# A change to a kernel

A Trainium2 kernel in Tile for eight cores. Each change is traced through the code before it is run; then its result is given, and at the end why.

## The inputs

From the reference program:

~~~python
kernel_name = 'mk_prb_d1_jaxref_r4_a6d52a'
~~~

The reference program's inputs, by name, type and shape, before any split over the cores:

~~~text
L0_attn_x: bfloat16 [1, 4096, 256]
L0_attn_Wq: bfloat16 [256, 256]
L0_attn_bq: bfloat16 [256]
L0_attn_Wk: bfloat16 [256, 256]
L0_attn_bk: bfloat16 [256]
L0_attn_Wv: bfloat16 [256, 256]
L0_attn_bv: bfloat16 [256]
L0_attn_Wo: bfloat16 [256, 256]
L0_attn_bo: bfloat16 [256]
L0_attn_gamma: bfloat16 [256]
L0_attn_beta: bfloat16 [256]
L0_attn_W1: bfloat16 [256, 1024]
L0_attn_b1: bfloat16 [1024]
L0_attn_W2: bfloat16 [1024, 256]
L0_attn_b2: bfloat16 [256]
L0_ffn_gate_w: bfloat16 [8, 256]
L0_ffn_gate_b: bfloat16 [8]
L0_ffn_up_w: bfloat16 [8, 816, 256]
L0_ffn_up_b: bfloat16 [8, 816]
L0_ffn_gp_w: bfloat16 [8, 816, 256]
L0_ffn_gp_b: bfloat16 [8, 816]
L0_ffn_down_w: bfloat16 [8, 256, 816]
L0_ffn_down_b: bfloat16 [8, 256]
~~~

## The kernel

This version passes the check below.

~~~python
import concourse.bass as bass
from concourse import mybir
from concourse.dve_ops import TENSOR_MUL_SAT
FP = mybir.dt.float32
BF = mybir.dt.bfloat16
I32 = mybir.dt.int32
I16 = mybir.dt.int16
U32 = mybir.dt.uint32
ACT = mybir.ActivationFunctionType
ALU = mybir.AluOpType
AX = mybir.AxisListType
ENG = mybir.EngineType
NEG = -1e30
BIG = 3.0e38
def input_shard_spec():
    return {}
def kernel(tc, ins, outs):
    nc = tc.nc
    x = ins["L0_attn_x"][0]
    out = outs[0][0]
    D, T, E, F, FF = 256, 512, 8, 816, 1024
    scale = 32.0 ** -0.5
    why = "the core index is in range(8)"
    with tc.sbuf_pool(name="const", bufs=1) as cp, \
         tc.sbuf_pool(name="work", bufs=2) as wp, \
         tc.psum_pool(name="psS", bufs=2) as psS, \
         tc.psum_pool(name="psA", bufs=2) as psA, \
         tc.psum_pool(name="psM", bufs=4) as psM:
        def ps(pool=psM):
            return pool.tile([128, 512], FP, name="mm", tag="mm")
        def psb(pool=psM):
            return pool.tile([128, 1024], BF, name="mmb", tag="mm")
        ident = cp.tile([128, 128], BF, name="ident")
        nc.gpsimd.memset(ident[:], 0.0)
        nc.gpsimd.affine_select(out=ident[:], in_=ident[:], compare_op=ALU.not_equal, fill=1.0,
                                base=0, pattern=[[-1, 128]], channel_multiplier=1)
        mhalf = cp.tile([128, 8], FP, name="mhalf")
        nc.gpsimd.memset(mhalf[:], -0.5)
        pid_s = nc.sync.partition_id()
        own = cp.tile([128, 4, D], BF, name="x_own")
        halo = cp.tile([128, D], BF, name="x_halo")
        lstart = nc.s_assert_within(pid_s * T - (pid_s > 0) * 64, 0, 4032, skip_runtime_bounds_check_because=why)
        rstart = nc.s_assert_within(pid_s * T + T - (pid_s > 6) * 64, 0, 4032, skip_runtime_bounds_check_because=why)
        nc.sync.dma_start(out=own[:], in_=x[bass.ds(pid_s * T, T), :].rearrange("(t p) d -> p t d", p=128))
        nc.sync.dma_start(out=halo[0:64, :], in_=x[bass.ds(lstart, 64), :])
        nc.sync.dma_start(out=halo[64:128, :], in_=x[bass.ds(rstart, 64), :])
        W = {}
        def load_w(n):
            W[n] = cp.tile([128, 2, D], BF, name=n)
            nc.sync.dma_start(out=W[n][:], in_=ins["L0_attn_" + n][:, :].rearrange("(k p) n -> p k n", p=128))
        for n in ("Wk", "Wq", "Wv"):
            load_w(n)
        w1 = cp.tile([128, 2, FF], BF, name="w1")
        w2 = cp.tile([128, 8, D], BF, name="w2")
        two = "(a b) -> a b"
        RQ, RK, RV, RGW, NA = 0, 2, 4, 6, 22
        rowa = cp.tile([NA, 128], BF, name="rowa")
        for at, n, src in ((RGW, 16, ins["L0_ffn_gate_w"][:, :].rearrange("e (k b) -> (e k) b", b=128)),
                           (RK, 2, ins["L0_attn_bk"][:].rearrange(two, b=128)),
                           (RQ, 2, ins["L0_attn_bq"][:].rearrange(two, b=128)),
                           (RV, 2, ins["L0_attn_bv"][:].rearrange(two, b=128))):
            nc.scalar.dma_start(out=rowa[at:at + n, :], in_=src)
        gbb = cp.tile([128, 1, E], BF, name="gbb")
        nc.scalar.dma_start(out=gbb[:, 0, :], in_=ins["L0_ffn_gate_b"][None, :].broadcast_to([128, E]))
        gT, uT, dT = [], [], []
        dL = cp.tile([128, E, D], BF, name="dL")
        for e in range(E):
            g = cp.tile([128, 2, F], BF, name=f"gT{e}")
            u = cp.tile([128, 2, F], BF, name=f"uT{e}")
            d = cp.tile([128, 6, D], BF, name=f"dT{e}")
            nc.sync.dma_start_transpose(out=g[:], in_=ins["L0_ffn_gp_w"][e])
            nc.sync.dma_start_transpose(out=u[:], in_=ins["L0_ffn_up_w"][e])
            if e == 0:
                load_w("Wo")
                nc.sync.dma_start_transpose(out=dL[:].rearrange("p e d -> p (e d)").rearrange("p (o n) -> p o n", o=1),
                                            in_=ins["L0_ffn_down_w"][:, :, 688:816].rearrange("e d f -> (e d) f"))
            nc.sync.dma_start_transpose(out=d[:], in_=ins["L0_ffn_down_w"][e][:, 0:768])
            gT.append(g); uT.append(u); dT.append(d)
            if e == 1:
                nc.sync.dma_start(out=w1[:], in_=ins["L0_attn_W1"][:, :].rearrange("(k p) n -> p k n", p=128))
                nc.sync.dma_start(out=w2[:], in_=ins["L0_attn_W2"][:, :].rearrange("(k p) n -> p k n", p=128))
        wq, wk, wv, wo = W["Wq"], W["Wk"], W["Wv"], W["Wo"]
        def down_w(e, m, k):
            return dT[e][:, m, k * 128:(k + 1) * 128] if m < 6 else dL[:, e, k * 128:(k + 1) * 128]
        ones = cp.tile([128, 128], BF, name="ones")
        nc.vector.memset(ones[:], 1.0)
        zero = cp.tile([128, 128], BF, name="zero")
        nc.vector.memset(zero[:], 0.0)
        tri = cp.tile([128, 128], BF, name="tri")
        nc.vector.memset(tri[:], 1.0)
        masks = cp.tile([128, 3, 256], BF, name="masks")
        nc.vector.memset(masks[:], 0.0)
        tab = cp.tile([128, 9, 64], BF, name="tab")
        nc.vector.memset(tab[:], 0.0)
        nc.vector.memset(tab[:, 0, :], NEG)
        nc.vector.memset(tab[:, 8, :], NEG)
        last = cp.tile([128, 1], FP, name="last")
        nc.vector.memset(last[:], 1.0)
        nc.vector.memset(last[0:80, :], 0.0)
        pid_v = nc.gpsimd.partition_id()
        for i in range(3):
            nc.gpsimd.affine_select(out=masks[:, i, :], in_=masks[:, i, :], compare_op=ALU.is_ge, fill=NEG,
                                    base=0, pattern=[[1, 256]], channel_multiplier=-1)
            nc.gpsimd.affine_select(out=masks[:, i, :], in_=masks[:, i, :], compare_op=ALU.is_ge, fill=NEG,
                                    base=128, pattern=[[-1, 256]], channel_multiplier=1)
            if i == 0:
                nc.gpsimd.tensor_tensor(out=masks[:, 0, 0:64], in0=masks[:, 0, 0:64],
                                        in1=tab[:, bass.ds(pid_v, 1), :], op=ALU.add)
        def ln_stats(src, n, nm):
            st = wp.tile([128, n, 6], FP, name="st" + nm)
            mv = wp.tile([128, n, 2], FP, name="mv" + nm)
            for i in range(n):
                nc.vector.bn_stats(out=st[:, i, :], in_=src(i))
            for i in range(n):
                nc.vector.bn_aggr(out=mv[:, i, :], in_=st[:, i, :])
            rs = wp.tile([128, n], FP, name="rs" + nm)
            nc.gpsimd.tensor_scalar(rs[:], mv[:, :, 1], 1e-5, None, ALU.add)
            nc.gpsimd.tensor_tensor(out=rs[:], in0=rs[:], in1=mhalf[:, 0:n], op=ALU.pow)
            return mv, rs
        with tc.high_priority():
            mv, rs = ln_stats(lambda i: own[:, i, :] if i < 4 else halo[:], 5, "1")
        xn = cp.tile([128, 5, D], BF, name="xn")
        for i in (4, 0, 1, 2, 3):
            src = own[:, i, :] if i < 4 else halo[:]
            nc.vector.tensor_scalar(xn[:, i, :], src, mv[:, i, 0:1], rs[:, i:i + 1], ALU.subtract, ALU.mult)
        nc.gpsimd.tensor_tensor(out=masks[:, 2, 192:256], in0=masks[:, 2, 192:256],
                                in1=tab[:, bass.ds(pid_v + 1, 1), :], op=ALU.add)
        nc.gpsimd.affine_select(out=tri[:], in_=tri[:], compare_op=ALU.is_ge, fill=0.0,
                                base=0, pattern=[[1, 128]], channel_multiplier=-1)
        iota8 = cp.tile([128, 1, E], FP, name="iota8")
        nc.gpsimd.iota(iota8[:], pattern=[[0, 1], [1, E]], base=0, channel_multiplier=0, allow_small_or_imprecise_dtypes=True)
        iotap = cp.tile([128, 1], FP, name="iotap")
        nc.gpsimd.iota(iotap[:], pattern=[[0, 1]], base=0, channel_multiplier=1, allow_small_or_imprecise_dtypes=True)
        iota = cp.tile([128, 1024], I16, name="iota")
        nc.gpsimd.iota(iota[:], pattern=[[1, 1024]], base=0, channel_multiplier=0)
        xT = cp.tile([128, 2, 512], BF, name="xT")
        for k in range(2):
            p = psb(psA)
            for t in range(4):
                nc.tensor.transpose(p[:, t * 128:(t + 1) * 128], own[:, t, k * 128:(k + 1) * 128], ident[:])
            nc.scalar.copy(xT[:, k, :], p[:, 0:512])
        cola = cp.tile([128, NA], FP, name="cola")
        colab = cp.tile([128, NA], BF, name="colab")
        p = psb(psA)
        nc.tensor.transpose(p[:, 0:NA], rowa[:], ident[0:NA, 0:NA])
        nc.vector.tensor_copy(cola[:], p[:, 0:NA])
        nc.vector.tensor_copy(colab[:], p[:, 0:NA])
        qb = cp.tile([128, 2], FP, name="qb")
        nc.vector.tensor_scalar(qb[:], cola[:, RQ:RQ + 2], scale, None, ALU.mult)
        gwT = colab[:, RGW:RGW + 16].rearrange("p (e k) -> p k e", k=2)
        pgate = ps(psA)
        for t in range(4):
            for k in range(2):
                nc.tensor.matmul(pgate[:, t * E:(t + 1) * E], xT[:, k, t * 128:(t + 1) * 128], gwT[:, k, :],
                                 start=k == 0, stop=k == 1)
        for k in range(2):
            nc.tensor.matmul(pgate[:, 32:40], ones[:], gwT[:, k, :], start=k == 0, stop=k == 1)
        xnT = cp.tile([128, 2, 640], BF, name="xnT")
        for k in range(2):
            p = psb()
            for t in range(4):
                nc.tensor.transpose(p[:, t * 128:(t + 1) * 128], xn[:, t, k * 128:(k + 1) * 128], ident[:])
            nc.tensor.transpose(p[:, 512:640], xn[:, 4, k * 128:(k + 1) * 128], ident[:])
            if k == 0:
                nc.vector.tensor_copy(xnT[:, k, 64:576], p[:, 0:512])
                nc.vector.tensor_copy(xnT[:, k, 0:64], p[:, 512:576])
                nc.vector.tensor_copy(xnT[:, k, 576:640], p[:, 576:640])
            else:
                nc.scalar.copy(xnT[:, k, 64:576], p[:, 0:512])
                nc.scalar.copy(xnT[:, k, 0:64], p[:, 512:576])
                nc.scalar.copy(xnT[:, k, 576:640], p[:, 576:640])
        qT = cp.tile([128, 2, 512], BF, name="qT")
        kT = cp.tile([128, 2, 640], BF, name="kT")
        for m in range(2):
            for c0, c1 in ((0, 512), (512, 640)):
                p = ps()
                for k in range(2):
                    nc.tensor.matmul(p[:, 0:c1 - c0], wk[:, k, m * 128:(m + 1) * 128], xnT[:, k, c0:c1], start=k == 0, stop=k == 1)
                nc.scalar.activation(kT[:, m, c0:c1], p[:, 0:c1 - c0], ACT.Identity, bias=cola[:, RK + m:RK + m + 1])
            p = ps()
            for k in range(2):
                nc.tensor.matmul(p[:], wq[:, k, m * 128:(m + 1) * 128], xnT[:, k, 64:576], start=k == 0, stop=k == 1)
            nc.scalar.activation(qT[:, m, :], p[:], ACT.Identity, bias=qb[:, m:m + 1], scale=scale)
        v = cp.tile([128, 5, 8, 33], BF, name="v")
        nc.vector.memset(v[:, :, :, 32:33], 1.0)
        for j in range(5):
            p = ps()
            for k in range(2):
                nc.tensor.matmul(p[:, 0:D], xnT[:, k, j * 128:(j + 1) * 128], wv[:, k, :], start=k == 0, stop=k == 1)
            nc.scalar.copy(v[:, j, :, 0:32], p[:, 0:D].rearrange("p (h d) -> p h d", h=8))
        lg = cp.tile([128, 4, E], FP, name="lg")
        G = cp.tile([128, 1, E], FP, name="G")
        nc.vector.tensor_copy(G[:, 0, :], pgate[:, 32:40])
        nc.vector.tensor_tensor(out=lg[:], in0=G[:].broadcast_to([128, 4, E]), in1=mv[:, 0:4, 0:1].broadcast_to([128, 4, E]), op=ALU.mult)
        nc.vector.tensor_tensor(out=lg[:], in0=pgate[:, 0:32].rearrange("p (t e) -> p t e", t=4), in1=lg[:], op=ALU.subtract)
        rs3 = rs[:].rearrange("p (t o) -> p t o", o=1)[:, 0:4, :]
        nc.vector.tensor_tensor(out=lg[:], in0=lg[:], in1=rs3.broadcast_to([128, 4, E]), op=ALU.mult)
        nc.vector.tensor_tensor(out=lg[:], in0=lg[:], in1=gbb[:].broadcast_to([128, 4, E]), op=ALU.add)
        top = cp.tile([128, 4, 8], FP, name="top")
        idx = cp.tile([128, 4, 8], U32, name="idx")
        for t in range(4):
            nc.vector.max(out=top[:, t, :], in_=lg[:, t, :])
        for t in range(4):
            nc.vector.max_index(idx[:, t, :], top[:, t, :], lg[:, t, :])
        idf = cp.tile([128, 4, 2], FP, name="idf")
        nc.vector.tensor_copy(idf[:], idx[:, :, 0:2])
        M = cp.tile([128, 2, 4, E], FP, name="M")
        L = cp.tile([128, 2, 4, E], FP, name="L")
        i8 = iota8[:].broadcast_to([128, 4, E])
        for r in range(2):
            ir = idf[:, :, r:r + 1].broadcast_to([128, 4, E])
            nc.vector.tensor_tensor(out=M[:, r], in0=i8, in1=ir, op=ALU.is_equal)
            nc.vector.tensor_tensor(out=L[:, r], in0=i8, in1=ir, op=ALU.is_gt)
        sel = cp.tile([128, 2, 4, E], BF, name="sel")
        nc.vector.tensor_tensor(out=sel[:, 0], in0=M[:, 0], in1=M[:, 1], op=ALU.add)
        nc.vector.tensor_tensor(out=sel[:, 1], in0=L[:, 0], in1=L[:, 1], op=ALU.add)
        p = ps(psA)
        pos_ps = p[:, 0:32].rearrange("p (t e) -> p t e", t=4)
        nc.tensor.matmul(p[:, 0:32], tri[:], sel[:, 0].rearrange("p t e -> p (t e)"), start=True, stop=False, skip_group_check=True)
        for s in range(1, 4):
            nc.tensor.matmul(p[:, s * E:32], ones[:], sel[:, 0, 0:4 - s].rearrange("p t e -> p (t e)"),
                             start=False, stop=s == 3, skip_group_check=True)
        p2 = ps(psA)
        for r in range(2):
            for t in range(4):
                nc.tensor.matmul(p2[:, r * E:(r + 1) * E], ones[:], sel[:, r, t, :], start=t == 0, stop=t == 3)
        cnt = cp.tile([128, 2, E], I32, name="cnt")
        nc.vector.tensor_scalar(cnt[:, 0, :], p2[:, 0:E], 1.0, None, ALU.max)
        nc.vector.tensor_copy(cnt[:, 1, :], p2[:, E:2 * E])
        pos = cp.tile([128, 4, E], FP, name="pos")
        posl = cp.tile([128, 4, E], FP, name="posl")
        nc.vector.tensor_copy(pos[:], pos_ps)
        nc.vector.tensor_tensor(out=posl[:], in0=pos[:], in1=sel[:, 0], op=ALU.mult)
        nc.vector.tensor_scalar(posl[:], posl[:], -1.0, None, ALU.add)
        offb = p2[:, E:2 * E].rearrange("p (o e) -> p o e", o=1).broadcast_to([128, 4, E])
        nc.vector.tensor_tensor(out=pos[:], in0=offb, in1=pos[:], op=ALU.add)
        RG, RB, R1, RD, RGP, NB = 0, 2, 4, 12, 28, 84
        rowb = cp.tile([NB, 128], BF, name="rowb")
        gpb, upb = ins["L0_ffn_gp_b"], ins["L0_ffn_up_b"]
        for at, n, src in ((RGP, 48, gpb[:, 0:768].rearrange("e (m b) -> e m b", b=128)),
                           (RGP + 48, 8, gpb[:, 688:816]),
                           (RD, 16, ins["L0_ffn_down_b"][:, :].rearrange("e (k b) -> (e k) b", b=128)),
                           (R1, 8, ins["L0_attn_b1"][:].rearrange(two, b=128)),
                           (RG, 2, ins["L0_attn_gamma"][:].rearrange(two, b=128)),
                           (RB, 2, ins["L0_attn_beta"][:].rearrange(two, b=128))):
            nc.gpsimd.dma_start(out=rowb[at:at + n, :], in_=src)
        ubr = cp.tile([128, F], BF, name="ubr")
        nc.vector.memset(ubr[:], 0.0)
        nc.gpsimd.dma_start(out=ubr[0:E, :], in_=upb[:, :])
        bc = cp.tile([128, 4, D], BF, name="bc")
        for i, n in ((3, "bo"), (1, "beta"), (2, "b2"), (0, "gamma")):
            nc.gpsimd.dma_start(out=bc[:, i, :], in_=ins["L0_attn_" + n][None, :].broadcast_to([128, D]))
        yT = []
        for e in range(2):
            yT.append(cp.tile([128, 2, 512], BF, name=f"yT{e}"))
            nc.vector.memset(yT[e][:], 0.0)
        yT = [yT[e % 2] for e in range(E)]
        colb = cp.tile([128, NB], FP, name="colb")
        p = psb(psA)
        nc.tensor.transpose(p[:, 0:NB], rowb[:], ident[0:NB, 0:NB])
        nc.vector.tensor_copy(colb[:], p[:, 0:NB])
        nc.vector.memset(colb[0:80, RGP + 48:RGP + 56], 0.0)
        def col(r):
            return colb[:, r:r + 1]
        hints = "an expert gets at most one slot per token"
        offs = {}
        def extents(e):
            offs[e] = nc.values_load(cnt[0:1, 1, e:e + 1], engines=[ENG.Pool], min_val=0, max_val=1024,
                                     skip_runtime_bounds_check_because=hints)
            for eng, et in ((nc.tensor, ENG.PE), (nc.scalar, ENG.Activation), (nc.vector, ENG.DVE)):
                n = nc.values_load(cnt[0:1, 0, e:e + 1], engines=[et], min_val=1, max_val=512,
                                   skip_runtime_bounds_check_because=hints)
                eng.move_shape([eng.shape_register(e)], [[(1, n)]])
                if et == ENG.PE:
                    eng.move_shape([eng.shape_register(8 + e)], [[(0, n)]])
                if et == ENG.Activation:
                    eng.move_shape([eng.shape_register(8 + e)], [[(1, n), (512, 7)]])
        def pe(ap, e):
            return ap.shape_from_register(nc.tensor.shape_register(e))
        def ac(ap, e):
            return ap.shape_from_register(nc.scalar.shape_register(e))
        def dv(ap, e):
            return ap.shape_from_register(nc.vector.shape_register(e))
        bow = cp.tile([128, D], FP, name="bow")
        res = cp.tile([128, 4, D], FP, name="res")
        xres = cp.tile([128, 4, D], FP, name="xres")
        def residuals():
            p = ps(psA)
            for k in range(2):
                nc.tensor.matmul(p[:, 0:D], colab[:, RV + k:RV + k + 1].broadcast_to([128, 128]), wo[:, k, :], start=k == 0, stop=k == 1)
            nc.vector.tensor_tensor(out=bow[:], in0=p[:, 0:D], in1=bc[:, 3, :], op=ALU.add)
            nc.gpsimd.tensor_tensor(out=bc[:, 2, :], in0=bc[:, 2, :], in1=bc[:, 1, :], op=ALU.add)
            for t in range(4):
                nc.gpsimd.tensor_tensor(out=res[:, t, :], in0=xn[:, t, :], in1=bow[:], op=ALU.add)
            for t in range(4):
                nc.gpsimd.tensor_tensor(out=xres[:, t, :], in0=own[:, t, :], in1=bc[:, 2, :], op=ALU.add)
        z = cp.tile([128, 4, D], BF, name="z")
        P, PT, oo = {}, {}, {}
        def scores(t, bp):
            mi = 0 if t == 0 else (2 if t == 3 else 1)
            if bp == 0:
                P[t] = wp.tile([128, 8, 256], BF, name="P")
            mx = wp.tile([128, 2, 2], FP, name="mx")
            S = []
            for b in range(2):
                S.append(psS.tile([128, 2, 256], FP, name="S"))
                nc.tensor.matmul(S[b][:], ident[:], masks[:, mi:mi + 1, :].broadcast_to([128, 2, 256]), start=True, stop=False,
                                 skip_group_check=True)
            for o in range(2):
                for b in range(2):
                    r = 32 * (2 * bp + b)
                    nc.tensor.matmul(S[b][:, o, :], qT[r:r + 32, o, t * 128:(t + 1) * 128],
                                     kT[r:r + 32, o, t * 128:t * 128 + 256], start=False, stop=True,
                                     skip_group_check=True)
            for b in range(2):
                nc.vector.tensor_reduce(out=mx[:, b, :], in_=S[b][:], axis=AX.X, op=ALU.max, negate=True)
                for o in range(2):
                    nc.scalar.activation(P[t][:, o * 4 + 2 * bp + b, :], S[b][:, o, :], ACT.Exp, bias=mx[:, b, o:o + 1])
        def flip(t):
            PT[t] = wp.tile([128, 2, 8, 128], BF, name="PT")
            for kt in range(2):
                p = psb(psA)
                for h in range(8):
                    nc.tensor.transpose(p[:, h * 128:(h + 1) * 128], P[t][:, h, kt * 128:(kt + 1) * 128], ident[:])
                nc.vector.tensor_copy(PT[t][:, kt, :, :], p[:].rearrange("p (h q) -> p h q", h=8))
        def pv(t):
            O = ps(psA)
            for h in range(8):
                for kt in range(2):
                    nc.tensor.matmul(O[:, h * 33:(h + 1) * 33], PT[t][:, kt, h, :], v[:, t + kt, h, :],
                                     start=kt == 0, stop=kt == 1)
            Ov = O[:, 0:264].rearrange("p (h d) -> p h d", h=8)
            rc = wp.tile([128, 8, 1], FP, name="rc")
            nc.vector.reciprocal(rc[:], Ov[:, :, 32:33])
            oo[t] = wp.tile([128, 8, 32], BF, name="o")
            nc.vector.tensor_tensor(out=oo[t][:], in0=Ov[:, :, 0:32], in1=rc[:].broadcast_to([128, 8, 32]), op=ALU.mult)
        def proj(t):
            oT = wp.tile([128, 2, 128], BF, name="oT")
            p = psb(psA)
            of = oo[t][:].rearrange("p h d -> p (h d)")
            for k in range(2):
                nc.tensor.transpose(p[:, k * 128:(k + 1) * 128], of[:, k * 128:(k + 1) * 128], ident[:])
            nc.vector.tensor_copy(oT[:], p[:, 0:256].rearrange("p (k q) -> p k q", k=2))
            p = ps(psA)
            for k in range(2):
                nc.tensor.matmul(p[:, 0:D], oT[:, k, :], wo[:, k, :], start=k == 0, stop=k == 1)
            x1pre = wp.tile([128, D], FP, name="x1pre")
            nc.vector.tensor_tensor(out=x1pre[:], in0=p[:, 0:D], in1=res[:, t, :], op=ALU.add)
            mv2, rs2 = ln_stats(lambda i: x1pre[:], 1, "2")
            nc.vector.tensor_scalar(z[:, t, :], x1pre[:], mv2[:, 0, 0:1], rs2[:, 0:1], ALU.subtract, ALU.mult)
            x1 = wp.tile([128, D], FP, name="x1")
            nc.gpsimd.tensor_tensor(out=x1[:], in0=z[:, t, :], in1=bc[:, 0, :], op=ALU.mult)
            nc.gpsimd.tensor_tensor(out=xres[:, t, :], in0=x1[:], in1=xres[:, t, :], op=ALU.add)
        x1T = cp.tile([128, 2, 512], BF, name="x1T", tag="xT")
        hT = cp.tile([128, 8, 512], BF, name="hT")
        def ffn_in(k):
            p = psb(psA)
            for t in range(4):
                nc.tensor.transpose(p[:, t * 128:(t + 1) * 128], z[:, t, k * 128:(k + 1) * 128], ident[:])
            nc.vector.tensor_scalar(x1T[:, k, :], p[:, 0:512], col(RG + k), col(RB + k), ALU.mult, ALU.add)
        def ffn_up(m):
            p = psS.tile([128, 512], FP, name="S")
            for k in range(2):
                nc.tensor.matmul(p[:], w1[:, k, m * 128:(m + 1) * 128], x1T[:, k, :], start=k == 0, stop=k == 1)
            nc.scalar.activation(hT[:, m, :], p[:], ACT.Gelu, bias=col(R1 + m))
        def ffn_down(t):
            p = ps(psA)
            for k in range(8):
                nc.tensor.matmul(p[:, 0:D], hT[:, k, t * 128:(t + 1) * 128], w2[:, k, :], start=k == 0, stop=k == 7)
            nc.vector.tensor_tensor(out=xres[:, t, :], in0=p[:, 0:D], in1=xres[:, t, :], op=ALU.add)
        Yp = cp.tile([128, 2, 1536], BF, name="Yp")
        xg, hh = {}, {}
        def gather(e):
            extents(e)
            Pe = wp.tile([128, 4, 512], BF, name="Pe")
            for t in range(4):
                nc.vector.tensor_scalar(dv(Pe[:, t, :], e), dv(iota[:, 0:512], e), posl[:, t, e:e + 1], None, ALU.is_equal)
            xg[e] = wp.tile([128, 2, 512], BF, name="xg")
            for k in range(2):
                p = ps()
                for t in range(4):
                    nc.tensor.matmul(pe(p[:], e), xn[:, t, k * 128:(k + 1) * 128], pe(Pe[:, t, :], e), start=t == 0, stop=t == 3)
                nc.scalar.activation(ac(xg[e][:, k, :], e), ac(p[:], e), ACT.Copy)
            hh[e] = wp.tile([128, 7, 512], BF, name="hh")
        def glu(e, m):
            c0 = m * 128 if m < 6 else 688
            pg, pu = ps(), ps()
            for k in range(2):
                nc.tensor.matmul(pe(pg[:], e), gT[e][:, k, c0:c0 + 128], pe(xg[e][:, k, :], e), start=k == 0, stop=k == 1)
            gs = wp.tile([128, 512], BF, name="gs", bufs=3)
            if m < 6:
                nc.scalar.activation(ac(gs[:], e), ac(pg[:], e), ACT.Identity, bias=col(RGP + e * 6 + m))
            else:
                nc.scalar.activation(ac(gs[:], e), ac(pg[:], e), ACT.Identity, bias=col(RGP + 48 + e), scale=last[:])
            nc.tensor.matmul(pe(pu[:], e), ubr[:, c0:c0 + 128],
                             ident[:, e:e + 1].broadcast_to([128, 512]).shape_from_register(nc.tensor.shape_register(8 + e)),
                             start=True, stop=False)
            for k in range(2):
                nc.tensor.matmul(pe(pu[:], e), uT[e][:, k, c0:c0 + 128], pe(xg[e][:, k, :], e), start=False, stop=k == 1)
            nc.vector.custom_op(TENSOR_MUL_SAT, out=dv(hh[e][:, m, :], e), in0=dv(pu[:], e), in1=dv(gs[:], e), s0=BIG, s1=-BIG)
        def silu(e):
            nc.scalar.activation(ac(hh[e][:], 8 + e), ac(hh[e][:], 8 + e), ACT.Silu)
        def down(e):
            for k in range(2):
                p = ps()
                for m in range(7):
                    nc.tensor.matmul(pe(p[:], e), down_w(e, m, k), pe(hh[e][:, m, :], e), start=m == 0, stop=m == 6)
                nc.vector.tensor_scalar(dv(yT[e][:, k, :], e), dv(p[:], e), col(RD + 2 * e + k), None, ALU.add)
            nc.gpsimd.tensor_copy(Yp[:, :, bass.ds(offs[e], 512)], yT[e][:])
        meta = cp.tile([128, 2, 4, 3], BF, name="meta")
        gp = cp.tile([128, 2, 4], FP, name="gp")
        ms = cp.tile([128, 8, 4], FP, name="ms")
        C = []
        def weights():
            ex = cp.tile([128, 4, E], FP, name="ex")
            nc.vector.tensor_tensor(out=ex[:], in0=top[:], in1=top[:, :, 0:1].broadcast_to([128, 4, E]), op=ALU.subtract)
            nc.scalar.activation(ex[:], ex[:], ACT.Exp)
            Z = cp.tile([128, 4], FP, name="Z")
            nc.vector.tensor_reduce(out=Z[:], in_=ex[:], axis=AX.X, op=ALU.add)
            nc.vector.scalar_tensor_tensor(Z[:], Z[:], 1e-20, ex[:, :, 0], ALU.mult, ALU.add)
            nc.vector.tensor_tensor(out=Z[:], in0=Z[:], in1=ex[:, :, 1], op=ALU.add)
            nc.vector.reciprocal(Z[:], Z[:])
            for t in range(4):
                nc.vector.memset(meta[:, :, t, 0:1], 128.0 * t)
            for r in range(2):
                nc.vector.tensor_copy(meta[:, r, :, 1], iotap[:].broadcast_to([128, 4]))
                nc.vector.tensor_tensor(out=meta[:, r, :, 2], in0=ex[:, :, r], in1=Z[:], op=ALU.mult)
            for r in range(2):
                nc.vector.tensor_tensor(out=M[:, r], in0=M[:, r], in1=pos[:], op=ALU.mult)
                nc.vector.tensor_reduce(out=gp[:, r], in_=M[:, r], axis=AX.X, op=ALU.add)
            nc.vector.tensor_scalar(gp[:], gp[:], -1.0, None, ALU.add)
        pm = {}
        def slots(i):
            if i == 0:
                pm[0] = ps(psA)
                nc.tensor.matmul(pm[0][:, 0:32], zero[:], ident[:, 0:32], start=True, stop=False, skip_group_check=True)
            r, t = i // 4, i % 4
            P2 = wp.tile([128, 1024], BF, name="P2", tag="Pe")
            nc.vector.tensor_scalar(P2[:], iota[:], gp[:, r, t:t + 1], None, ALU.is_equal)
            for c in range(8):
                nc.tensor.matmul(pm[0][:, c * 4:c * 4 + 3], P2[:, c * 128:(c + 1) * 128], meta[:, r, t, :],
                                 start=False, stop=i == 7, skip_group_check=True)
            if i == 7:
                nc.vector.tensor_copy(ms[:, :, 0:3], pm[0][:, 0:32].rearrange("p (c f) -> p c f", c=8)[:, :, 0:3])
                nc.vector.tensor_tensor(out=ms[:, :, 3], in0=ms[:, :, 0], in1=ms[:, :, 1], op=ALU.add)
        def spread(c):
            if c % 4 == 0:
                C.append(wp.tile([128, 4, 512], BF, name="C", tag="P"))
            nc.vector.tensor_scalar(C[c // 4][:, c % 4, :], iota[:, 0:512], ms[:, c, 3:4], ms[:, c, 2:3], ALU.is_equal, ALU.mult)
        def seq(*steps):
            return list(steps)
        def merge(a, b):
            na, nb = len(a), len(b)
            i = j = 0
            while i < na or j < nb:
                if j >= nb or (i < na and i * nb <= j * na):
                    a[i](); i += 1
                else:
                    b[j](); j += 1
        def expert_in(e):
            return [lambda: gather(e)] + [lambda m=m: glu(e, m) for m in range(7)]
        with tc.manual_schedule(engines={ENG.PE, ENG.Activation, ENG.DVE}):
            scores(0, 0)
            scores(0, 1)
            residuals()
            merge([lambda: scores(1, 0), lambda: flip(0), lambda: scores(1, 1), lambda: pv(0), lambda: proj(0),
                   lambda: scores(2, 0), lambda: flip(1), lambda: weights(), lambda: pv(1), lambda: proj(1)],
                  expert_in(0) + expert_in(1))
            merge([lambda: scores(2, 1), lambda: flip(2), lambda: pv(2), lambda: proj(2)],
                  [lambda: silu(0), lambda: silu(1), lambda: gather(2), lambda: down(0), lambda: glu(2, 0), lambda: glu(2, 1), lambda: down(1)])
            merge([lambda: scores(3, 0), lambda: scores(3, 1), lambda: flip(3), lambda: pv(3), lambda: proj(3)],
                  [lambda m=m: glu(2, m) for m in range(2, 7)] + expert_in(3))
            merge([lambda: silu(2), lambda: silu(3), lambda: gather(4), lambda: down(2)] + expert_in(4)[1:] + [lambda: down(3)],
                  [lambda k=k: ffn_in(k) for k in range(2)] + [lambda m=m: ffn_up(m) for m in range(8)])
            merge([lambda: silu(4)] + expert_in(5) + [lambda: down(4), lambda: silu(5)],
                  [lambda t=t: ffn_down(t) for t in range(4)] + [lambda i=i: slots(i) for i in range(8)])
            merge(expert_in(6) + [lambda: down(5), lambda: silu(6)] + expert_in(7) + [lambda: down(6), lambda: silu(7)],
                  [lambda c=c: spread(c) for c in range(8)])
            down(7)
        yn = [cp.tile([128, 4, D], BF, name="yna", tag="qT"), cp.tile([128, 4, D], BF, name="ynb", tag="z")]
        for h in range(2):
            p = psb()
            for c in range(4):
                for k in range(2):
                    nc.tensor.transpose(p[:, (c * 2 + k) * 128:(c * 2 + k + 1) * 128],
                                        Yp[:, k, (h * 4 + c) * 128:(h * 4 + c + 1) * 128], ident[:])
            pvw = p[:].rearrange("p (c d) -> p c d", c=4)
            if h == 0:
                nc.vector.tensor_copy(yn[0][:], pvw)
            else:
                nc.scalar.copy(yn[1][:], pvw)
        fin = cp.tile([128, 4, D], BF, name="fin")
        for t in range(4):
            p = ps()
            for c in range(8):
                nc.tensor.matmul(p[:, 0:D], C[c // 4][:, c % 4, t * 128:(t + 1) * 128], yn[c // 4][:, c % 4, :], start=c == 0, stop=c == 7)
            nc.vector.tensor_tensor(out=fin[:, t, :], in0=p[:, 0:D], in1=xres[:, t, :], op=ALU.add)
        every = [wp.tile([128, 8, D], BF, name=f"every{t}", tag="PT") for t in range(2)] + \
                [cp.tile([128, 8, D], BF, name=f"every{t}", tag=g) for t, g in ((2, "w1"), (3, "w2"))]
        ov = out[:, :].rearrange("(r t p) d -> t p r d", t=4, p=128)
        with tc.collective(replica_groups=[list(range(8))], shared_outs=[a[:] for a in every], sems=4) as cc:
            for t in range(4):
                cc.remote_dma_broadcast_einops(every[t][:], fin[:, t, :], remote_sem=cc.sems[t], repeat="R p f -> S p R f")
            for t in range(4):
                cc.wait_inc(cc.sems[t], 16, acquire=[every[t][:]])
                nc.sync.dma_start(out=ov[t], in_=every[t][:])
~~~

## The check

Each version is built for the chip and then run in the instruction-level simulator with its race detector on. The run must end, and the outputs must be finite and agree with the reference within bounds. A version can fail by a data race, a semaphore race, a deadlock, NaN or inf, wrong values, a read of memory that it has not written, or a refusal by the build. The simulator fills memory that was never written with NaN and refuses most reads of bytes that still belong to an earlier tile. Tile gives a tile its slot at its first write; tiles of one tag take their slots in the order in which the code first writes them, while other ready work may be reordered; a deadlock over slots is found when the kernel is built.

## Change 1, to the kernel above

~~~diff
--- before.py
+++ after.py
@@ -94,9 +94,6 @@
         nc.vector.memset(tab[:], 0.0)
         nc.vector.memset(tab[:, 0, :], NEG)
         nc.vector.memset(tab[:, 8, :], NEG)
-        last = cp.tile([128, 1], FP, name="last")
-        nc.vector.memset(last[:], 1.0)
-        nc.vector.memset(last[0:80, :], 0.0)
         pid_v = nc.gpsimd.partition_id()
         for i in range(3):
             nc.gpsimd.affine_select(out=masks[:, i, :], in_=masks[:, i, :], compare_op=ALU.is_ge, fill=NEG,
@@ -234,19 +231,19 @@
         nc.vector.tensor_scalar(posl[:], posl[:], -1.0, None, ALU.add)
         offb = p2[:, E:2 * E].rearrange("p (o e) -> p o e", o=1).broadcast_to([128, 4, E])
         nc.vector.tensor_tensor(out=pos[:], in0=offb, in1=pos[:], op=ALU.add)
-        RG, RB, R1, RD, RGP, NB = 0, 2, 4, 12, 28, 84
+        RG, RB, R1, RD, NB = 0, 2, 4, 12, 28
         rowb = cp.tile([NB, 128], BF, name="rowb")
-        gpb, upb = ins["L0_ffn_gp_b"], ins["L0_ffn_up_b"]
-        for at, n, src in ((RGP, 48, gpb[:, 0:768].rearrange("e (m b) -> e m b", b=128)),
-                           (RGP + 48, 8, gpb[:, 688:816]),
-                           (RD, 16, ins["L0_ffn_down_b"][:, :].rearrange("e (k b) -> (e k) b", b=128)),
+        ubr = cp.tile([128, F], BF, name="ubr")
+        gbr = cp.tile([128, F], BF, name="gbr")
+        nc.vector.memset(ubr[:], 0.0)
+        nc.vector.memset(gbr[:], 0.0)
+        nc.gpsimd.dma_start(out=gbr[0:E, :], in_=ins["L0_ffn_gp_b"][:, :])
+        nc.gpsimd.dma_start(out=ubr[0:E, :], in_=ins["L0_ffn_up_b"][:, :])
+        for at, n, src in ((RD, 16, ins["L0_ffn_down_b"][:, :].rearrange("e (k b) -> (e k) b", b=128)),
                            (R1, 8, ins["L0_attn_b1"][:].rearrange(two, b=128)),
                            (RG, 2, ins["L0_attn_gamma"][:].rearrange(two, b=128)),
                            (RB, 2, ins["L0_attn_beta"][:].rearrange(two, b=128))):
             nc.gpsimd.dma_start(out=rowb[at:at + n, :], in_=src)
-        ubr = cp.tile([128, F], BF, name="ubr")
-        nc.vector.memset(ubr[:], 0.0)
-        nc.gpsimd.dma_start(out=ubr[0:E, :], in_=upb[:, :])
         bc = cp.tile([128, 4, D], BF, name="bc")
         for i, n in ((3, "bo"), (1, "beta"), (2, "b2"), (0, "gamma")):
             nc.gpsimd.dma_start(out=bc[:, i, :], in_=ins["L0_attn_" + n][None, :].broadcast_to([128, D]))
@@ -259,9 +256,9 @@
         p = psb(psA)
         nc.tensor.transpose(p[:, 0:NB], rowb[:], ident[0:NB, 0:NB])
         nc.vector.tensor_copy(colb[:], p[:, 0:NB])
-        nc.vector.memset(colb[0:80, RGP + 48:RGP + 56], 0.0)
         def col(r):
             return colb[:, r:r + 1]
+        nc.vector.memset(dL[0:80, :, :], 0.0)
         hints = "an expert gets at most one slot per token"
         offs = {}
         def extents(e):
@@ -296,33 +293,29 @@
                 nc.gpsimd.tensor_tensor(out=xres[:, t, :], in0=own[:, t, :], in1=bc[:, 2, :], op=ALU.add)
         z = cp.tile([128, 4, D], BF, name="z")
         P, PT, oo = {}, {}, {}
-        def scores(t, bp):
+        def scores(t, g):
             mi = 0 if t == 0 else (2 if t == 3 else 1)
-            if bp == 0:
+            if g == 0:
                 P[t] = wp.tile([128, 8, 256], BF, name="P")
-            mx = wp.tile([128, 2, 2], FP, name="mx")
-            S = []
-            for b in range(2):
-                S.append(psS.tile([128, 2, 256], FP, name="S"))
-                nc.tensor.matmul(S[b][:], ident[:], masks[:, mi:mi + 1, :].broadcast_to([128, 2, 256]), start=True, stop=False,
+            mx = wp.tile([128, 2], FP, name="mx", bufs=4)
+            S = psS.tile([128, 2, 256], FP, name="S")
+            nc.tensor.matmul(S[:], ident[:], masks[:, mi:mi + 1, :].broadcast_to([128, 2, 256]), start=True, stop=False,
+                             skip_group_check=True)
+            r = 32 * g
+            for o in range(2):
+                nc.tensor.matmul(S[:, o, :], qT[r:r + 32, o, t * 128:(t + 1) * 128],
+                                 kT[r:r + 32, o, t * 128:t * 128 + 256], start=False, stop=True,
                                  skip_group_check=True)
+            nc.vector.tensor_reduce(out=mx[:], in_=S[:], axis=AX.X, op=ALU.max, negate=True)
             for o in range(2):
-                for b in range(2):
-                    r = 32 * (2 * bp + b)
-                    nc.tensor.matmul(S[b][:, o, :], qT[r:r + 32, o, t * 128:(t + 1) * 128],
-                                     kT[r:r + 32, o, t * 128:t * 128 + 256], start=False, stop=True,
-                                     skip_group_check=True)
-            for b in range(2):
-                nc.vector.tensor_reduce(out=mx[:, b, :], in_=S[b][:], axis=AX.X, op=ALU.max, negate=True)
-                for o in range(2):
-                    nc.scalar.activation(P[t][:, o * 4 + 2 * bp + b, :], S[b][:, o, :], ACT.Exp, bias=mx[:, b, o:o + 1])
+                nc.scalar.activation(P[t][:, o * 4 + g, :], S[:, o, :], ACT.Exp, bias=mx[:, o:o + 1])
         def flip(t):
             PT[t] = wp.tile([128, 2, 8, 128], BF, name="PT")
             for kt in range(2):
                 p = psb(psA)
                 for h in range(8):
                     nc.tensor.transpose(p[:, h * 128:(h + 1) * 128], P[t][:, h, kt * 128:(kt + 1) * 128], ident[:])
-                nc.vector.tensor_copy(PT[t][:, kt, :, :], p[:].rearrange("p (h q) -> p h q", h=8))
+                (nc.vector.tensor_copy if kt == 0 else nc.scalar.copy)(PT[t][:, kt, :, :], p[:].rearrange("p (h q) -> p h q", h=8))
         def pv(t):
             O = ps(psA)
             for h in range(8):
@@ -334,16 +327,18 @@
             nc.vector.reciprocal(rc[:], Ov[:, :, 32:33])
             oo[t] = wp.tile([128, 8, 32], BF, name="o")
             nc.vector.tensor_tensor(out=oo[t][:], in0=Ov[:, :, 0:32], in1=rc[:].broadcast_to([128, 8, 32]), op=ALU.mult)
-        def proj(t):
-            oT = wp.tile([128, 2, 128], BF, name="oT")
+        oT = {}
+        def turn(t):
+            oT[t] = wp.tile([128, 2, 128], BF, name="oT")
             p = psb(psA)
             of = oo[t][:].rearrange("p h d -> p (h d)")
             for k in range(2):
                 nc.tensor.transpose(p[:, k * 128:(k + 1) * 128], of[:, k * 128:(k + 1) * 128], ident[:])
-            nc.vector.tensor_copy(oT[:], p[:, 0:256].rearrange("p (k q) -> p k q", k=2))
+            nc.vector.tensor_copy(oT[t][:], p[:, 0:256].rearrange("p (k q) -> p k q", k=2))
+        def proj(t):
             p = ps(psA)
             for k in range(2):
-                nc.tensor.matmul(p[:, 0:D], oT[:, k, :], wo[:, k, :], start=k == 0, stop=k == 1)
+                nc.tensor.matmul(p[:, 0:D], oT[t][:, k, :], wo[:, k, :], start=k == 0, stop=k == 1)
             x1pre = wp.tile([128, D], FP, name="x1pre")
             nc.vector.tensor_tensor(out=x1pre[:], in0=p[:, 0:D], in1=res[:, t, :], op=ALU.add)
             mv2, rs2 = ln_stats(lambda i: x1pre[:], 1, "2")
@@ -370,34 +365,30 @@
             nc.vector.tensor_tensor(out=xres[:, t, :], in0=p[:, 0:D], in1=xres[:, t, :], op=ALU.add)
         Yp = cp.tile([128, 2, 1536], BF, name="Yp")
         xg, hh = {}, {}
+        Pe = {}
+        def pick(e):
+            extents(e)
+            Pe[e] = wp.tile([128, 4, 512], BF, name="Pe")
+            for t in range(4):
+                nc.vector.tensor_scalar(dv(Pe[e][:, t, :], e), dv(iota[:, 0:512], e), posl[:, t, e:e + 1], None, ALU.is_equal)
         def gather(e):
-            extents(e)
-            Pe = wp.tile([128, 4, 512], BF, name="Pe")
-            for t in range(4):
-                nc.vector.tensor_scalar(dv(Pe[:, t, :], e), dv(iota[:, 0:512], e), posl[:, t, e:e + 1], None, ALU.is_equal)
             xg[e] = wp.tile([128, 2, 512], BF, name="xg")
             for k in range(2):
                 p = ps()
                 for t in range(4):
-                    nc.tensor.matmul(pe(p[:], e), xn[:, t, k * 128:(k + 1) * 128], pe(Pe[:, t, :], e), start=t == 0, stop=t == 3)
+                    nc.tensor.matmul(pe(p[:], e), xn[:, t, k * 128:(k + 1) * 128], pe(Pe[e][:, t, :], e), start=t == 0, stop=t == 3)
                 nc.scalar.activation(ac(xg[e][:, k, :], e), ac(p[:], e), ACT.Copy)
-            hh[e] = wp.tile([128, 7, 512], BF, name="hh")
+            hh[e] = wp.tile([128, 7, 512], BF, name="hh", bufs=3)
         def glu(e, m):
             c0 = m * 128 if m < 6 else 688
             pg, pu = ps(), ps()
-            for k in range(2):
-                nc.tensor.matmul(pe(pg[:], e), gT[e][:, k, c0:c0 + 128], pe(xg[e][:, k, :], e), start=k == 0, stop=k == 1)
-            gs = wp.tile([128, 512], BF, name="gs", bufs=3)
-            if m < 6:
-                nc.scalar.activation(ac(gs[:], e), ac(pg[:], e), ACT.Identity, bias=col(RGP + e * 6 + m))
-            else:
-                nc.scalar.activation(ac(gs[:], e), ac(pg[:], e), ACT.Identity, bias=col(RGP + 48 + e), scale=last[:])
-            nc.tensor.matmul(pe(pu[:], e), ubr[:, c0:c0 + 128],
-                             ident[:, e:e + 1].broadcast_to([128, 512]).shape_from_register(nc.tensor.shape_register(8 + e)),
-                             start=True, stop=False)
-            for k in range(2):
-                nc.tensor.matmul(pe(pu[:], e), uT[e][:, k, c0:c0 + 128], pe(xg[e][:, k, :], e), start=False, stop=k == 1)
-            nc.vector.custom_op(TENSOR_MUL_SAT, out=dv(hh[e][:, m, :], e), in0=dv(pu[:], e), in1=dv(gs[:], e), s0=BIG, s1=-BIG)
+            for pp, br, ww in ((pg, gbr, gT), (pu, ubr, uT)):
+                nc.tensor.matmul(pe(pp[:], e), br[:, c0:c0 + 128],
+                                 ident[:, e:e + 1].broadcast_to([128, 512]).shape_from_register(nc.tensor.shape_register(8 + e)),
+                                 start=True, stop=False)
+                for k in range(2):
+                    nc.tensor.matmul(pe(pp[:], e), ww[e][:, k, c0:c0 + 128], pe(xg[e][:, k, :], e), start=False, stop=k == 1)
+            nc.vector.custom_op(TENSOR_MUL_SAT, out=dv(hh[e][:, m, :], e), in0=dv(pu[:], e), in1=dv(pg[:], e), s0=BIG, s1=-BIG)
         def silu(e):
             nc.scalar.activation(ac(hh[e][:], 8 + e), ac(hh[e][:], 8 + e), ACT.Silu)
         def down(e):
@@ -405,7 +396,10 @@
                 p = ps()
                 for m in range(7):
                     nc.tensor.matmul(pe(p[:], e), down_w(e, m, k), pe(hh[e][:, m, :], e), start=m == 0, stop=m == 6)
-                nc.vector.tensor_scalar(dv(yT[e][:, k, :], e), dv(p[:], e), col(RD + 2 * e + k), None, ALU.add)
+                if k == 0:
+                    nc.vector.tensor_scalar(dv(yT[e][:, k, :], e), dv(p[:], e), col(RD + 2 * e + k), None, ALU.add)
+                else:
+                    nc.scalar.activation(ac(yT[e][:, k, :], e), ac(p[:], e), ACT.Identity, bias=col(RD + 2 * e + k))
             nc.gpsimd.tensor_copy(Yp[:, :, bass.ds(offs[e], 512)], yT[e][:])
         meta = cp.tile([128, 2, 4, 3], BF, name="meta")
         gp = cp.tile([128, 2, 4], FP, name="gp")
@@ -430,15 +424,16 @@
                 nc.vector.tensor_reduce(out=gp[:, r], in_=M[:, r], axis=AX.X, op=ALU.add)
             nc.vector.tensor_scalar(gp[:], gp[:], -1.0, None, ALU.add)
         pm = {}
+        P2 = {}
+        def mark(i):
+            P2[i] = wp.tile([128, 1024], BF, name="P2", tag="Pe")
+            nc.vector.tensor_scalar(P2[i][:], iota[:], gp[:, i // 4, i % 4:i % 4 + 1], None, ALU.is_equal)
         def slots(i):
             if i == 0:
                 pm[0] = ps(psA)
                 nc.tensor.matmul(pm[0][:, 0:32], zero[:], ident[:, 0:32], start=True, stop=False, skip_group_check=True)
-            r, t = i // 4, i % 4
-            P2 = wp.tile([128, 1024], BF, name="P2", tag="Pe")
-            nc.vector.tensor_scalar(P2[:], iota[:], gp[:, r, t:t + 1], None, ALU.is_equal)
             for c in range(8):
-                nc.tensor.matmul(pm[0][:, c * 4:c * 4 + 3], P2[:, c * 128:(c + 1) * 128], meta[:, r, t, :],
+                nc.tensor.matmul(pm[0][:, c * 4:c * 4 + 3], P2[i][:, c * 128:(c + 1) * 128], meta[:, i // 4, i % 4, :],
                                  start=False, stop=i == 7, skip_group_check=True)
             if i == 7:
                 nc.vector.tensor_copy(ms[:, :, 0:3], pm[0][:, 0:32].rearrange("p (c f) -> p c f", c=8)[:, :, 0:3])
@@ -447,36 +442,32 @@
             if c % 4 == 0:
                 C.append(wp.tile([128, 4, 512], BF, name="C", tag="P"))
             nc.vector.tensor_scalar(C[c // 4][:, c % 4, :], iota[:, 0:512], ms[:, c, 3:4], ms[:, c, 2:3], ALU.is_equal, ALU.mult)
-        def seq(*steps):
-            return list(steps)
-        def merge(a, b):
-            na, nb = len(a), len(b)
+        steps = {"S": scores, "T": flip, "V": pv, "O": turn, "W": proj, "R": residuals, "X": weights,
+                 "i": ffn_in, "f": ffn_up, "d": ffn_down, "p": pick, "G": gather, "m": glu, "s": silu, "D": down,
+                 "k": mark, "l": slots, "c": spread}
+        def run(a, b=""):
+            a, b = a.split(), b.split()
             i = j = 0
-            while i < na or j < nb:
-                if j >= nb or (i < na and i * nb <= j * na):
-                    a[i](); i += 1
+            while i < len(a) or j < len(b):
+                if j >= len(b) or (i < len(a) and i * len(b) <= j * len(a)):
+                    w = a[i]
+                    i += 1
                 else:
-                    b[j](); j += 1
-        def expert_in(e):
-            return [lambda: gather(e)] + [lambda m=m: glu(e, m) for m in range(7)]
+                    w = b[j]
+                    j += 1
+                steps[w[0]](*[int(c) for c in w[1:]])
         with tc.manual_schedule(engines={ENG.PE, ENG.Activation, ENG.DVE}):
-            scores(0, 0)
-            scores(0, 1)
-            residuals()
-            merge([lambda: scores(1, 0), lambda: flip(0), lambda: scores(1, 1), lambda: pv(0), lambda: proj(0),
-                   lambda: scores(2, 0), lambda: flip(1), lambda: weights(), lambda: pv(1), lambda: proj(1)],
-                  expert_in(0) + expert_in(1))
-            merge([lambda: scores(2, 1), lambda: flip(2), lambda: pv(2), lambda: proj(2)],
-                  [lambda: silu(0), lambda: silu(1), lambda: gather(2), lambda: down(0), lambda: glu(2, 0), lambda: glu(2, 1), lambda: down(1)])
-            merge([lambda: scores(3, 0), lambda: scores(3, 1), lambda: flip(3), lambda: pv(3), lambda: proj(3)],
-                  [lambda m=m: glu(2, m) for m in range(2, 7)] + expert_in(3))
-            merge([lambda: silu(2), lambda: silu(3), lambda: gather(4), lambda: down(2)] + expert_in(4)[1:] + [lambda: down(3)],
-                  [lambda k=k: ffn_in(k) for k in range(2)] + [lambda m=m: ffn_up(m) for m in range(8)])
-            merge([lambda: silu(4)] + expert_in(5) + [lambda: down(4), lambda: silu(5)],
-                  [lambda t=t: ffn_down(t) for t in range(4)] + [lambda i=i: slots(i) for i in range(8)])
-            merge(expert_in(6) + [lambda: down(5), lambda: silu(6)] + expert_in(7) + [lambda: down(6), lambda: silu(7)],
-                  [lambda c=c: spread(c) for c in range(8)])
-            down(7)
+            run("p0 S00 S01")
+            run("R S02 S03 S10 T0 S11 V0 S12 O0 S13 X W0",
+                "G0 p1 m00 m01 m02 m03 m04 G1 m05 m06")
+            run("S20 T1 S21 V1 S22 O1 S23 W1 s0", "p2 m10 m11 m12 m13 m14 G2 m15 m16 s1")
+            run("S30 T2 S31 V2 S32 O2 S33 W2", "p3 m20 m21 D0 m22 m23 D1 G3 m24 m25 m26")
+            run("s2 T3 V3 O3 W3", "m30 m31 p4 m32 m33 D2 m34 G4 m35 m36 s3")
+            run("m40 i0 i1 m41 f0 f1 f2 f3 f4 f5 f6 f7", "m42 p5 m43 D3 m44 m45 G5 m46")
+            run("s4 d0 d1 d2 d3 k0", "m50 m51 m52 m53 D4 m54 p6 m55 G6 m56 s5")
+            run("k1 l0 k2 l1 k3 l2 k4 l3 k5 l4 k6 l5 k7 l6 l7", "m60 m61 m62 D5 m63 m64 m65 m66 s6")
+            run("p7 G7 m70 m71 m72 D6 m73 m74 m75 m76 s7", "c0 c1 c2 c3 c4 c5 c6 c7")
+            run("D7")
         yn = [cp.tile([128, 4, D], BF, name="yna", tag="qT"), cp.tile([128, 4, D], BF, name="ynb", tag="z")]
         for h in range(2):
             p = psb()
~~~

### Trace

1. The diff in order.
 - `last` and its two memsets go.
 - `rowb`/`colb` shrink from 84 to 28 rows or columns. The gate bias now sits in `gbr` [128, 816] beside `ubr`, and the `colb` memset goes.
 - `dL[0:80]` is zeroed.
 - `scores(t, g)` handles one 32-row group with one `psS` tile; `mx` is [128, 2] with 4 bufs.
 - `flip` copies its second half on ScalarE; `proj` is split into `turn` and `proj`.
 - `pick` is split from `gather`; `hh` gets 3 bufs; tag `gs` goes.
 - `glu` runs both bias matmuls and feeds `pu` and `pg` to the custom op.
 - `down` writes half of `yT` with ScalarE; `slots` is split into `mark` and `slots`.
 - `run` with strings replaces `merge`.

2. Rows of `rowb`: RG 0-1, RB 2-3, R1 4-11, RD 12-27. All 28 are loaded before `rowb[:]` is transposed, and the highest column read is RD + 2*7 + 1 = 27. Nothing remaining reads `RGP` or `last`. This closes.

3. Does the removed masking of chunk 6 double-count features 688..767? Chunk 5 covers 640..767 and chunk 6 covers 688..815, so rows 0..79 of chunk 6 repeat. Formerly `last` and the zeroed `colb` made `gs` zero there. Now `nc.vector.memset(dL[0:80, :, :], 0.0)` zeroes the matching weight rows. The hidden values stay finite, so they contribute 0. The memset follows the transpose DMA in code and overlaps its bytes; Tile tracks that write after write. It precedes `D0`. Closed.

4. Bias by matmul: `br[:, c0:c0 + 128]` is stationary and `ident[:, e:e+1]` broadcast is moving, which selects row e. Rows 0..7 come from the DMA and the rest are zeroed first by `nc.vector.memset(gbr[:], 0.0)`. `start=True` opens the bank and two matmuls add. `pg` and `pu` are separate tiles, thus separate banks. The sums are right.

5. The product: `in0=dv(pu[:], e), in1=dv(pg[:], e)`. Both come from `ps()`, whose default pool is `psM`, a PSUM pool. Earlier, `in1` was `gs`, an SBUF tile that ScalarE had filled from `pg`. Is an instruction with two PSUM tensor inputs legal on VectorE? The Trainium skill's PSUM page says that a VectorE instruction may take at most one tensor input from PSUM, and that the second of two is read as zeros with no error raised by the chip. The exceptions named are pointer scalars and the MATCH_VALUE_LOAD pairs. `s0` and `s1` are immediates, and `pg` is a stream of n elements, so neither exception applies. No other VectorE instruction here does this: `offb` is paired with SBUF `pos`, and `Ov` with SBUF `rc`.

6. Consequence of step 5. If the build enforces the rule, it refuses at `m00`, the first glu. If it does not and the simulator follows the chip, `pg` reads as 0. Then `hh` is 0 after the multiply, Silu(0) is 0, and every expert yields only its down bias: wrong values. Whether the builder enforces it is not printed.

7. Slots of tag `Pe` (2 bufs). First writes run p0, p1, p2, p3, p4, p5, p6, k0..k7, p7. p2 takes p0's slot and G0 is in the run before; p3 follows G1; p4 follows G2. In the seventh run, the interleave of 6 and 11 items puts k0 after `G6`; it takes p5's slot, and G5 is earlier. k1 takes p6's slot after G6. In `k1 l0 k2 l1 k3`, k2 follows l0, and p7 follows l6. No cycle.

8. Slots of `hh` (3 bufs): m30 needs D0 (run 4, while m30 is in run 5); m40 needs D1; m50 needs D2; m60 needs D3 (run 6); m70 needs D4 (run 7). Each is earlier. `xg` (2): G2 follows m06, G3 follows m16, G4 follows m26. `P`: S20 follows T0, S30 follows T1, c0 follows T2, c4 follows T3. `PT` and `oT` follow V and W likewise. s4 is issued first in run 7 and D4 later. No deadlock.

9. Data order: X is in run 2, before k0; W3 in run 5, before i0; f7 before d0; l7 before c0. `pm[0]` holds one `psA` slot during run 8, where no other step uses `psA`. Closed.

10. `scores`: each S bank receives the 128-row mask matmul, then two matmuls of one row group. Different groups use different tiles, and two live tiles never share a bank. Over g = 0..3, heads `o*4 + g` cover 0..7. Closed.

11. Space in bytes per partition, padded to 32. Const:
 - ident to halo 2848, four W 4096, w1 and w2 8192, rowa and gbb 288: 15424.
 - gT and uT 52224, dT 24576, dL 4096: 96320.
 - ones, zero, tri 768; masks 1536; tab 1152; xn 2560; iotas 2112; xT 2048; cola, colab, qb 192: 106688.
 - xnT 2560, qT 2048, kT 2560, v 2656: 116512.
 - Router tiles 1408: 117920.
 - rowb 256, ubr and gbr 3264, bc 2048, yT 4096, colb 128: 127712.
 - bow, res, xres 9216; z 2048; hT 8192; Yp 6144; meta to Z 384; fin 2048: 155744.

 Work: statistics 640, P 8192, mx 128, PT 8192, rc 64, o and oT 2048, x1pre and x1 4096, Pe 8192, xg 4096, hh 21504: 57152.
 Total 212896, against 208 KiB = 212992. It fits by 96 bytes on this count, but the skill gives that limit only as approximate. A hidden reserve would also refuse the build.

12. `down` with k == 1: a ScalarE Identity from PSUM to bf16 SBUF with a column bias, legal. `flip`'s ScalarE copy from PSUM is legal. `pick` runs `extents` before `G` uses the registers.

13. Weighing. Scheduling, slots and masking hold. The certain fault is the custom op with two PSUM tensor inputs, met at the first glu on every schedule. A refusal by the build comes before any value could be wrong, and the thin space margin points to the same class. Wrong values from a zeroed `pg` are the alternative if the build lets it through. The forecast is a refusal.

Verdict before the run: the build refuses it (chance of passing: 23 in 100).

### Result

The version was refused by the build.

~~~text
AssertionError: custom_op TENSOR_MUL_SAT: in0 and in1 are both PSUM; copy one to SBUF first
~~~

## Trying a fix

Step 5 found this: TENSOR_MUL_SAT's in0 is `pu` and its in1 is `pg`, both `psM` tiles. One must reach SBUF first. Step 11 leaves 96 bytes, too few for a `gs` tile, so ScalarE copies `pg` into its own chunk of `hh`.

~~~diff
--- before.py
+++ after.py
@@ -389,5 +389,6 @@
                 for k in range(2):
                     nc.tensor.matmul(pe(pp[:], e), ww[e][:, k, c0:c0 + 128], pe(xg[e][:, k, :], e), start=False, stop=k == 1)
-            nc.vector.custom_op(TENSOR_MUL_SAT, out=dv(hh[e][:, m, :], e), in0=dv(pu[:], e), in1=dv(pg[:], e), s0=BIG, s1=-BIG)
+            nc.scalar.activation(ac(hh[e][:, m, :], e), ac(pg[:], e), ACT.Copy)
+            nc.vector.custom_op(TENSOR_MUL_SAT, out=dv(hh[e][:, m, :], e), in0=dv(pu[:], e), in1=dv(hh[e][:, m, :], e), s0=BIG, s1=-BIG)
         def silu(e):
             nc.scalar.activation(ac(hh[e][:], 8 + e), ac(hh[e][:], 8 + e), ACT.Silu)
~~~

The custom op now has one PSUM input, and Tile orders it after the copy. It overwrites the elements it reads, index for index, in bf16 as `gs` was. No tile is added, so the total stays 212896 bytes. The first write of `hh` moves to ScalarE, still in the same glu and after the down that frees its slot. The risks are a refusal of the operation in place and the 96-byte margin, untested so far. Chance of passing: 80 in 100.

The patched version was refused by the build.

~~~text
ValueError: Not enough space for pool "work" with 55.8125 kb per partition, max_allocated=0 in MemoryType.SB. There was 55.75 kb per partition left
Pool allocated at kernel.py:25
~~~

### A second try, on top of the first

The first fault is gone, and the space doubt of step 11 now shows. Pool `work` needs 55.8125 kb, that is 57152 bytes, exactly the trace's count; 55.75 kb, or 57088 bytes, are left. The shortage is 64 bytes, since 160 bytes fewer remain than 212992 minus 155744. The change added 7168 bytes for the third `hh` slot, 1632 for `gbr` and 64 for `mx`, against 3072 for `gs` and 256 for `last`, `rowb` and `colb`. Two `hh` slots would not do: m20 comes before D0 in one run string, a cycle. A repair must free at least 64 bytes. `tab` holds 1152 bytes and is last read by the two mask additions on GpSimd; `bow`, 1024 bytes, is first written later, in `residuals`, so it can take that slot.

~~~diff
--- before.py
+++ after.py
@@ -279,5 +279,5 @@
         def dv(ap, e):
             return ap.shape_from_register(nc.vector.shape_register(e))
-        bow = cp.tile([128, D], FP, name="bow")
+        bow = cp.tile([128, D], FP, name="bow", tag="tab")
         res = cp.tile([128, 4, D], FP, name="res")
         xres = cp.tile([128, 4, D], FP, name="xres")
~~~

The constants shrink by 1024 bytes, so 58112 are left for the 57152 of `work`, a margin of 960. The first write of `bow` waits for the last mask addition, which needs only `tab`, `masks` and the core index, so no cycle arises. Both names already follow the kernel's practice of sharing a tag in `const`. What remains is that slots and races were never checked past this refusal, including the copy into `hh`. Chance of passing: 85 in 100.

The patched version passed the check.

The run confirms both patches together in the simulator; on a chip the patched version was not run. They cure the operand fault and the space shortage. Given up are `pg`'s direct, unrounded path and `bow`'s independence from the mask additions. "Step 11 leaves 96 bytes" was false: `work` lacked 64. `rowb` saved nothing; `last` and `colb` make the 256. Neither `tab` nor `bow` shared a tag before.

## Why change 1 failed

The Trainium skill's PSUM page allows a VectorE instruction at most one tensor input from PSUM. Before the change, ScalarE's write of `gs` protected the custom op: it added the gate bias and also carried the gate to SBUF. The change moved the bias into a matmul and dropped that write, so the gate reached the custom op straight from PSUM.

The second rule is about space: pools share what the builder leaves, so a total near the nominal limit proves nothing. Before the change the same count gives 207360 bytes, 5536 fewer, which left room.

On a chip. The build refuses this version, so no program exists and nothing reaches a chip.

The trace in hindsight. Step 5 decided it: it traced both inputs to `psM` and ruled out the exceptions. The first result settles step 6's open question for this op. Step 11's work total of 57152 is the builder's own figure, but "It fits by 96 bytes on this count" did not hold in the build: 160 bytes fewer were left after the constants than it reckoned. Its warning of a hidden reserve proved apt, though the message does not say whether a reserve or a miscount of the constants took them. The patched version's pass bears out the slots and order of steps 7 to 9, with the first write of `hh` moved to ScalarE and `bow` in the slot of `tab`.

To carry over. When a change removes a ScalarE step between a matmul and a two-input VectorE instruction, check whether that step also moved the operand to SBUF, and recheck that at most one tensor input is left in PSUM. Treat a space total that fits by less than a few hundred bytes as open.
